# A change to a kernel

A Trainium2 kernel in raw Bass. Each change is traced through the code before it is run; then its result is given, and at the end why.

## The inputs

From the reference program:

~~~python
kernel_name = 'mk_gps_d1_gnn_r8_819f4f'
~~~

The reference program's inputs, by name, type and shape:

~~~text
x: float32 [6250, 256]
src: int32 [100000]
dst: int32 [100000]
L0_gnn_Wq: float32 [256, 256]
L0_gnn_Wk: float32 [256, 256]
L0_gnn_Wv: float32 [256, 256]
L0_gnn_Wo: float32 [256, 256]
L0_gnn_gamma: float32 [256]
L0_gnn_beta: float32 [256]
L0_mix_Wqkv: float32 [256, 768]
L0_mix_Wout: float32 [256, 256]
L0_mix_gamma: float32 [256]
L0_ffn_attention_mask: float32 [8, 1, 1, 512]
L0_ffn_wr: float32 [256, 1]
L0_ffn_br: float32 [1]
L0_ffn_w1: float32 [256, 1024]
L0_ffn_b1: float32 [1024]
L0_ffn_w2: float32 [1024, 256]
L0_ffn_b2: float32 [256]
~~~

## The kernel

This version passes the check below. Parts that the changes do not touch are left out, as marked.

~~~python
from contextlib import ExitStack
import numpy as np
import concourse.bass as bass
from concourse import mybir
F32 = mybir.dt.float32
BF16 = mybir.dt.bfloat16
I32 = mybir.dt.int32
ALU = mybir.AluOpType
ACT = mybir.ActivationFunctionType
AX = mybir.AxisListType.X
P = 128
N, D = 6250, 256
E = 100000
HEADS, DH = 8, 32
FF = 4 * D
NB = -(-N // P)
NLAST = N - (NB - 1) * P
TILES = -(-E // P)
ELAST = E - (TILES - 1) * P
GROUP = 16
QUADS = GROUP // 4
STEPS = -(-(TILES + NB - 1) // GROUP) * GROUP
TURNS = STEPS // GROUP
SROWS = -(-STEPS // P)
SALL = SROWS * P
SCALE = float(DH) ** -0.5
KEEP = max(1, N // 2) - 1
EPS = 1e-5
# ... lines 29 to 40 stand in the diff
    def now(self):
        v = self.base + self.n
        return v if self.turn is None else self.turn * self.per + v
    def inc(self, ins):
        ins.then_inc(self.sem, 1)
        self.n += 1
    def wait(self):
        self.eng.wait_ge(self.sem, self.now())
    def link(self, ins):
        self.inc(ins)
        self.wait()
# ... lines 52 to 59 left out
    def __init__(self, region, at=0):
        self.region, self.at = region, at
# ... lines 62 to 70 left out
        self.first = isinstance(i, int) and self.k < 1
# ... lines 72 to 80 left out
def ds(start, size):
    return bass.ds(start, size)
def need(eng, sem, value):
    if not isinstance(value, int) or value > 0:
        eng.wait_ge(sem, value)
def step_values(nc, m, engine, table, at, n, top):
    return nc.values_load_multi_w_load_instructions(
        m.TAB[table:table + 1, ds(at, n)], engines=bass.OrderedEngineSet([engine]), min_val=0, max_val=top,
        skip_runtime_bounds_check_because="made from a sum of NB - 1 comparisons")[1]
def setup_phase(nc, m, a):
    X = m.ring[:, 0:NB * D].rearrange("p (b c) -> p b c", b=NB)
    take = Carver(m.work)
    by_step = lambda v: v.rearrange("p (r e) -> p r e", r=SROWS)
# ... lines 94 to 100 stand in the diff
    PADI = take(P, I32)
    PASSED = take(SROWS * NB).rearrange("p (r b) -> p r b", r=SROWS)
    DROW, SROW, KEY, MASK, MASK2 = (by_step(take(SROWS * P)) for _ in range(5))
    DINT, SINT = (by_step(take(SROWS * P, I32)) for _ in range(2))
    RELB = by_step(take(SROWS * P // 2, BF16))
# ... lines 106 to 119 left out
    with ExitStack() as ctx:
        sem = lambda n: m.sem(n)
        PT = ctx.enter_context(nc.psum_tensor("PT", [P, 4, 512], F32))
        PC = ctx.enter_context(nc.psum_tensor("PC", [P, 512], F32))
        w_in, e_in, rows_in, end_set, end_in = (sem(n) for n in ("w_in", "e_in", "rows_in", "end_set", "end_in"))
        x_in = [sem(f"x_in{k}") for k in range(PARTS)]
        made, chain, counted, stat_var, stat_std = (sem(n) for n in (
# ... lines 127 to 135 left out
        def _(sp):
# ... lines 137 to 177 left out
        def _(pool):
# ... lines 179 to 210 left out
        def _(act):
# ... lines 212 to 221 left out
            mix = a.L0_mix_Wqkv.rearrange("(k p) n -> p k n", p=P)
# ... lines 223 to 242 left out
        def _(pe):
# ... lines 244 to 256 left out
        def _(dve):
# ... lines 258 to 263 left out
            dve.wait_ge(made, 3)
# ... lines 265 to 267 left out
            nc.vector.tensor_reduce(CUT, BELOW.rearrange("p r b -> p b r"), AX, ALU.add).then_inc(counted, 1)
            dve.wait_ge(counted, 2)
            t.link(nc.vector.tensor_tensor(CUT, PC[:, 0:NB], BLK, ALU.add))
            t.link(nc.vector.tensor_tensor(PASSED, last1(SID).broadcast_to(wide), block_row(CUT), ALU.is_ge))
            t.link(nc.vector.tensor_reduce(BF, PASSED[:, :, 1:NB], AX, ALU.add))
            t.link(nc.vector.tensor_tensor(TF, SID, BF, ALU.subtract))
# ... lines 274 to 287 stand in the diff
            t.link(nc.vector.tensor_scalar(HIGHI, PI, 4, None, ALU.arith_shift_right))
            t.inc(nc.vector.tensor_copy(LOW, LOWI))
# ... lines 290 to 298 left out
            nc.vector.tensor_copy(TABI[0:TABS * SROWS, :], PC[0:TABS * SROWS, P:2 * P]).then_inc(tab_made, 1)
# ... lines 300 to 303 left out
            t.wait()
# ... lines 305 to 349 left out
            t.link(nc.vector.reciprocal(m.rstd[:, :], m.rstd[:, :]))
def projection_phase(nc, m, a):
# ... lines 352 to 358 stand in the diff
    DIAG = take(D).rearrange("p (k c) -> p k c", k=2)
    with ExitStack() as ctx:
        sem = lambda n: m.sem(n)
        pair_sem = lambda n: [m.sem(f"{n}{u}") for u in range(2)]
        PX = ctx.enter_context(nc.psum_tensor("PX", [P, 2, 512], F32))
        PP = ctx.enter_context(nc.psum_tensor("PP", [P, 2, 6 * D], F32))
        xn_made, turned, xt_made, done = (sem(n) for n in ("p_xn", "p_turned", "p_xt", "p_done"))
# ... lines 366 to 372 stand in the diff
        def _(sp):
            def step(i, u):
                c = At(i, u)
                if c.real:
                    sp.wait_ge(xn_made, c.b + 1)
                    sp.dma_start(m.xn_d[ds(c.b * P, P), :], XN[:, c.u, :]).then_inc(xn_out[c.u], 16)
                    sp.wait_ge(xb_made, c.b + 1)
                    sp.dma_start(m.xb_d[ds(c.b * P, P), :], XB[:, c.u, :]).then_inc(xb_out[c.u], 16)
# ... lines 381 to 386 stand in the diff
                    sp.dma_start(m.mk_d[ds(c.b * P, P), :], MK[:, c.u, :]).then_inc(mix_out[c.u], 16)
                c = At(i, u, 3)
                if c.real:
                    sp.wait_ge(q_made, c.b + 1)
                    sp.dma_start(m.qs_d[ds(c.b * P, P), :], QM[:, c.u, :]).then_inc(qs_out[c.u], 16)
# ... lines 392 to 400 left out
        def _(pool):
            def step(i, u):
                c = At(i, u)
                if c.real:
                    if not c.first:
                        pool.wait_ge(xb_out[c.u], c.k * 16)
                    nc.gpsimd.tensor_tensor(XB[:, c.u, :], X[:, ds(c.b * D, D)], m.rows[:, 1, :], ALU.add).then_inc(xb_made, 1)
            staged(pool, step, 0)
        @block.scalar
        def _(act):
            def step(i, u):
                c = At(i, u)
                if c.real:
                    act.wait_ge(turned, c.b + 1)
                    need(act, done, c.b - 1)
                    nc.scalar.activation(XT[:, c.u, :, :], PX[:, c.u, 0:D].rearrange("p (k t) -> p k t", k=2),
                                         ACT.Copy).then_inc(xt_made, 1)
                c = At(i, u, 1)
                if c.real:
                    act.wait_ge(done, c.b + 1)
                    if not c.first:
                        act.wait_ge(mix_out[c.u], c.k * 32)
                    nc.scalar.activation(MV[:, c.u, :], PP[:, c.u, 4 * D:5 * D], ACT.Copy).then_inc(mv_copied, 1)
# ... lines 424 to 430 stand in the diff
                if c.real:
                    act.wait_ge(q_sub, c.b + 1)
                    nc.scalar.activation(QM[:, c.u, :], QM[:, c.u, :], ACT.Exp).then_inc(q_exp, 1)
            staged(act, step, 3)
        @block.tensor
        def _(pe):
            def step(i, u):
                c = At(i, u)
                if c.real:
                    pe.wait_ge(xn_made, c.b + 1)
                    for k in range(2):
                        ins = nc.tensor.transpose(PX[:, c.u, k * P:(k + 1) * P], XN[:, c.u, k * P:(k + 1) * P], m.ident[:, :])
                    ins.then_inc(turned, 1)
                c = At(i, u, 1)
                if c.real:
# ... lines 446 to 448 left out
                    for g in range(3):
                        for k in range(2):
                            ins = nc.tensor.matmul(PP[:, c.u, g * 512:(g + 1) * 512], XT[:, c.u, k, :],
# ... lines 452 to 455 left out
            for k in range(2):
                ins = nc.tensor.transpose(PX[:, 0, k * P:(k + 1) * P], TOP[:, k * P:(k + 1) * P], m.ident[:, :])
            ins.then_inc(top_turned, 1)
            pe.wait_ge(diag_made, 2)
            for k in range(2):
                ins = nc.tensor.matmul(PX[:, 1, k * P:(k + 1) * P], m.ones[:, :], DIAG[:, k, :], start=True, stop=True)
            ins.then_inc(spread, 1)
        @block.vector
        def _(dve):
# ... lines 465 to 467 left out
            def step(i, u):
                c = At(i, u)
                if c.real:
# ... lines 471 to 473 left out
                    nc.vector.tensor_scalar(XN[:, c.u, :], X[:, ds(c.b * D, D)], m.stat[:, ds(c.b, 1), 0], m.rstd[:, ds(c.b, 1)],
                                            ALU.subtract, ALU.mult).then_inc(xn_made, 1)
# ... lines 476 to 483 left out
                if c.real:
# ... lines 485 to 487 left out
                    t.link(nc.vector.tensor_reduce(QR[:, 0, :], q, AX, ALU.max))
                    if not c.first:
                        dve.wait_ge(qs_out[c.u], c.k * 16)
                    nc.vector.tensor_tensor(head(QM[:, c.u, :]), q, over(QR[:, 0, :]), ALU.subtract).then_inc(q_sub, 1)
                    dve.wait_ge(mk_copied, c.b + 1)
# ... lines 493 to 498 stand in the diff
            with dve.Fori(2, NB // 2) as i:
                t.enter(i - 2, 6)
# ... lines 501 to 511 left out
def edge_phase(nc, m, a):
    RING = m.ring.rearrange("p (s c) -> p s c", s=SLOTS)
    take = Carver(m.work)
    spare = Carver(m.WP.rearrange("p k n -> p (k n)"))
    OHT = take(2 * 8 * P).rearrange("p (h j e) -> p h j e", h=2, j=8)
    OH = take(2 * 8 * P).rearrange("p (h j n) -> p h j n", h=2, j=8)
    REL = take(8 * P, BF16).rearrange("p (h j e) -> p h j e", h=2, j=8)
# ... lines 519 to 525 stand in the diff
    RAW, YM, FACTOR = take(4), take(HEADS), take(HEADS)
    TOPS = take(8).rearrange("p (u k) -> p u k", u=2)
# ... lines 528 to 534 stand in the diff
    MIX = NB
# ... lines 536 to 546 stand in the diff
        kv_in = [sem(f"e_kv{k}") for k in range(2 * QUADS)]
        chunk_in = [sem(f"e_chunk{u}") for u in range(2)]
        q_out, mulled, scored, v_mulled, hot = (sem(n) for n in ("e_q", "e_mulled", "e_scored", "e_vmulled", "e_hot"))
        sc_turned, ends_made, ends_spread, subbed, exped, ex_turned = (sem(n) for n in (
            "e_scturned", "e_ends", "e_spread", "e_sub", "e_exp", "e_exturned"))
# ... lines 552 to 558 stand in the diff
        block = ctx.enter_context(nc.Block())
        def turns(eng, turn):
            for i in range(4):
                turn(i, i % 2)
            with eng.Fori(2, MIX // 2) as k:
                for u in range(2):
                    turn(k * 2 + u, u)
            for i in range(MIX // 2 * 2, TURNS + 2):
                turn(i, i % 2)
        def at_most(i, last):
# ... lines 569 to 574 stand in the diff
            return i * (per // 2) + (per - per // 2 * u)
        @block.sync
        def _(sp):
            def load_rel(i, h):
                sp.dma_start(REL[:, h, :, :], m.rel_rows[ds(i * GROUP + 8 * h, 8), :].rearrange("(o s) e -> o s e", o=1)
                             .broadcast_to([P, 8, P])).then_inc(rel_in[h], 16)
# ... lines 581 to 604 stand in the diff
            nc.gpsimd.memset(SAME, 0.0).then_inc(same, 1)
            for g in range(P // DH):
                pool.wait_ge(same, g + 1)
                nc.gpsimd.memset(SAME[g * DH:(g + 1) * DH, g * DH:(g + 1) * DH], 1.0).then_inc(same, 1)
            def turn(i, u):
                if at_most(i, TURNS - 1):
                    pool.wait_ge(idx_made[u], use(i, u, 2))
                    for q in range(QUADS):
                        if at_least(i, 2):
                            pool.wait_ge(v_mulled, i * 4 + (q - 7))
                        pool.sem_inc(passed, 1)
                        for j in range(4 * q, 4 * q + 4):
                            nc.gpsimd.indirect_dma_start(
# ... lines 618 to 627 stand in the diff
        def _(act):
            def index(i, u):
# ... lines 630 to 721 stand in the diff
                nc.tensor.matmul(PS_END, m.same_head[:, :], ENDS.rearrange("p e x -> p (e x)"),
                                 start=True, stop=True).then_inc(ends_spread, 1)
            def turn_weights(c, u):
                pe.wait_ge(exped, c + 1)
                nc.tensor.transpose(PS_EX, EXI[:, 0:P], m.ident[:, :]).then_inc(ex_turned, 1)
            def turn_factor(c, u):
# ... lines 728 to 769 stand in the diff
                ins = nc.tensor.transpose(PQ[:, 0, k * P:(k + 1) * P], CTX[:, k, :], m.ident[:, :])
            ins.then_inc(ctx_turned, 1)
            pe.wait_ge(ctxt_made, 1)
            for k in range(2):
                ins = nc.tensor.matmul(PQ[:, 1, k * D:(k + 1) * D], CTXT[:, k, :], m.Wout[:, k, :], start=True, stop=True)
            ins.then_inc(m_made, 1)
        @block.vector
        def _(dve):
            def hots_t(i, h):
                dve.wait_ge(rel_in[h], i * 16 + 16)
                need(dve, q_out, i * 4 + (2 * h - 2))
                nc.vector.tensor_scalar(OHT[:, h, :, :], REL[:, h, :, :], m.iota_col[:, 0:1], None,
                                        ALU.is_equal).then_inc(hot_t[h], 1)
            def hots(c, h):
                need(dve, stepped, c * GROUP + (8 * h - 8))
                nc.vector.tensor_tensor(OH[:, h, :, :], m.iota_row[:, :].rearrange("p (o n) -> p o n", o=1).broadcast_to([P, 8, P]),
                                        m.REL[:, ds(c * GROUP + 8 * h, 8)].rearrange("p (j o) -> p j o", o=1).broadcast_to([P, 8, P]),
                                        ALU.is_equal).then_inc(hot, 1)
            def multiply(i, u, q):
# ... lines 789 to 791 left out
                nc.vector.tensor_tensor(PR[:, q % 2, :, :], PQ[:, q % 2, :].rearrange("p (j c) -> p j c", j=4),
                                        quad(u, q)[:, :, 0:D], ALU.mult).then_inc(mulled, 1)
            def add_up(i, u, q):
                dve.wait_ge(mulled, i * 4 + (q + 1))
                if q == 0:
                    need(dve, sc_turned, i - 1)
                nc.vector.tensor_reduce(SC[:, u, :].rearrange("p (h j) -> p j h", h=HEADS)[:, 4 * q:4 * q + 4, :],
                                        PR[:, q % 2, :, :].rearrange("p j (h d) -> p j h d", d=DH), AX, ALU.add).then_inc(scored, 1)
# ... lines 800 to 808 stand in the diff
                cut = CT[:, u, CUT0:CUT0 + P + 1]
                t.link(nc.vector.tensor_tensor_scan(TOP, cut[:, 0:P], PS_SC, -BIG, ALU.add, ALU.max))
                t.link(nc.vector.tensor_tensor_scan(TOP[:, ::-1], cut[:, 1:P + 1][:, ::-1], TOP[:, ::-1], -BIG, ALU.add, ALU.max))
                nc.vector.tensor_tensor(ENDS, m.diag[:, :].rearrange("p (o x) -> p o x", o=1).broadcast_to([P, 2, GROUP]),
                                        TOP[:, 0:P:P - 1].rearrange("p (e o) -> p e o", o=1).broadcast_to([P, 2, GROUP]),
                                        ALU.mult).then_inc(ends_made, 1)
            def whole_top(t, c, u):
# ... lines 816 to 829 left out
                t.inc(nc.vector.tensor_tensor(EXI[:, 0:P], PS_SC, TOP, ALU.subtract))
                t.wait()
                dve.sem_inc(subbed, 1)
            def keep_alpha(c):
                dve.wait_ge(exped, c + 1)
# ... lines 835 to 845 stand in the diff
            def turn(i, u):
# ... lines 847 to 865 stand in the diff
                if soft:
                    whole_top(t, c, v)
# ... lines 868 to 889 stand in the diff
            for i in range(4):
                turn(i, i % 2)
            with dve.Fori(2, MIX // 2) as k:
                t.enter(k - 2, 18)
                for u in range(2):
                    turn(k * 2 + u, u)
# ... lines 896 to 903 stand in the diff
            dve.wait_ge(same, P // DH + 1)
            for k in range(2):
                nc.vector.scalar_tensor_tensor(out=CTX[:, k, :], in0=SUM[:, k, 0:P], scalar=RDEN[:, k:k + 1], in1=SAME,
# ... lines 907 to 911 left out
def output_phase(nc, m, a):
    X2 = m.ring[:, 0:NB * D]
    take = Carver(m.work)
    pair = lambda n: take(2 * n).rearrange("p (u c) -> p u c", u=2)
    NI, QI, XB, AI, YG, ZG, BASE = (pair(D) for _ in range(7))
    ATQ = pair(2 * D)
# ... lines 918 to 920 left out
    WM, MEAN = take(2 * D).rearrange("p (k c) -> p k c", k=2), take(2)
    with ExitStack() as ctx:
        sem = lambda n: m.sem(n)
        pair_sem = lambda n: [m.sem(f"{n}{u}") for u in range(2)]
        PT = ctx.enter_context(nc.psum_tensor("POT", [P, 2, 512], F32))
        PO = ctx.enter_context(nc.psum_tensor("POO", [P, 2, 512], F32))
# ... lines 927 to 936 left out
        def _(sp):
# ... lines 938 to 970 left out
        def _(act):
# ... lines 972 to 1006 left out
        def _(pe):
            def step(i, u):
                c = At(i, u)
                if c.real:
# ... lines 1011 to 1015 left out
                    for k in range(2):
                        ins = nc.tensor.transpose(PT[:, c.u, k * P:(k + 1) * P], AI[:, c.u, k * P:(k + 1) * P], m.ident[:, :])
# ... lines 1018 to 1026 left out
                    for k in range(2):
                        ins = nc.tensor.matmul(PO[:, c.u, D:2 * D], ATQ[:, c.u, D + k * P:D + (k + 1) * P], WM[:, k, :],
# ... lines 1029 to 1032 left out
        def _(dve):
# ... lines 1034 to 1095 left out
def feed_forward_phase(nc, m, a):
    KT = -(-KEEP // P)
# ... lines 1098 to 1101 left out
    take, spot = Carver(m.ring), Carver(m.work)
    HOT = take(NB * P).rearrange("p (b q) -> p b q", b=NB)
    LIST = take(NB * 2 * KT).rearrange("p (b k t) -> p b k t", b=NB, k=2)
    XG, BG, TMP, RES = (take(4 * D).rearrange("p (b c) -> p b c", b=4) for _ in range(4))
    W1 = spot(2 * FF).rearrange("p (k n) -> p k n", k=2)
    W2 = spot(2 * FF).rearrange("p (c n) -> p c n", c=8)
    HT = m.work[:, 4096:4096 + 8 * 512].rearrange("p (c t) -> p c t", c=8)
    XT = m.work[:, 4096 + 4096:4096 + 4096 + 1024].rearrange("p (k t) -> p k t", k=2)
    S = [m.work[:, 4096 + 5120 + 64 * k:4096 + 5120 + 64 * k + NB] for k in range(9)]
# ... lines 1111 to 1118 left out
    with ExitStack() as ctx:
        sem = lambda n: m.sem(n)
        PH = ctx.enter_context(nc.psum_tensor("PFH", [P, 4, 512], F32))
        PY = ctx.enter_context(nc.psum_tensor("PFY", [P, 2, 512], F32))
        PX = ctx.enter_context(nc.psum_tensor("PFX", [P, 2, 512], F32))
        PS, PL = PX[:, 0, :], PX[:, 1, :]
# ... lines 1125 to 1157 left out
            def scatter(i, b, n):
                if b == 0:
                    pool.wait_ge(iz, i + 1)
                pool.wait_ge(done, i * 4 + b + 1)
                pool.sem_inc(passed, 1)
                nc.gpsimd.indirect_dma_start(
                    out=a.out[:, :], out_offset=bass.IndirectOffsetOnAxis(ap=IS[0:n, b:b + 1], axis=0),
                    in_=RES[0:n, b, :], in_offset=None).then_inc(out_done[b], 16)
# ... lines 1166 to 1204 left out
        def _(pe):
# ... lines 1206 to 1221 left out
            def turn(i, n):
                for b in range(n):
                    pe.wait_ge(x_in[b], (i + 1) * 16)
                    for k in range(2):
                        ins = nc.tensor.transpose(PX[:, k, b * P:(b + 1) * P], XG[:, b, k * P:(k + 1) * P], m.ident[:, :])
                ins.then_inc(x_turned, 1)
            def hidden(i, n, first):
                pe.wait_ge(x_copied, i * 2 + 2)
                for c in range(8):
                    if c >= 4 or not first:
                        pe.wait_ge(h_act, i * 8 + c - 3)
                    for k in range(2):
                        ins = nc.tensor.matmul(PH[:, c % 4, 0:n], W1[:, k, c * P:(c + 1) * P], XT[:, k, 0:n],
                                               start=(k == 0), stop=(k == 1))
                    ins.then_inc(h_made, 1)
            def out(i, n, first):
                pe.wait_ge(h_act, i * 8 + 8)
                for b in range(n):
                    if b >= 2 or not first:
                        pe.wait_ge(y_taken, i * 4 + b - 1)
                    for c in range(8):
                        ins = nc.tensor.matmul(PY[:, b % 2, 0:D], HT[:, c, b * P:(b + 1) * P], W2[:, c, :],
# ... lines 1244 to 1261 left out
        def _(dve):
# ... lines 1263 to 1378 left out
def build_program(nc, a):
    m = Mem()
# ... lines 1381 to 1387 stand in the diff
        m.rows = sb("row_vectors", [P, 5, D])
        m.REL, m.SRC = sb("relative", [P, STEPS]), sb("source", [P, STEPS])
        m.IDX = sb("index", [P, SLOTS], I32)
        m.TAB = sb("step_tables", [TABS, SALL], I32)
# ... lines 1392 to 1396 left out
        m.weight = sb("weight", [P, NB])
        m.TOPB = sb("mix_k_top", [P, D])
        dram = lambda n, shape, dt=F32: nc.dram_tensor(n, shape, dt, kind="Internal").ap()
        m.dst_rows, m.src_rows = dram("dst_rows", [TILES, P], I32), dram("src_rows", [TILES, P], I32)
# ... lines 1401 to 1407 stand in the diff
            used = []
            m.sem = lambda name: used.append(nc.alloc_semaphore(name)) or used[-1]
# ... lines 1410 to 1428 left out
~~~

## The check

Each version is built for the chip and then run in the instruction-level simulator with its race detector on. The run must end, and the outputs must be finite and agree with the reference within bounds. A version can fail by a data race, a semaphore race, a deadlock, NaN or inf, wrong values, a read of memory that it has not written, or a refusal by the build. The simulator fills memory that was never written with NaN and refuses most reads of bytes that still belong to an earlier tile.

## Change 1, to the kernel above

~~~diff
--- before.py
+++ after.py
@@ -29,12 +29,15 @@
 BIG = 1e30
 HW = DH + 1
 AW = HEADS * HW
+KVW = D + AW
 SLOTS = 2 * GROUP
 BANK = 512
 MARK = 300
 CUT0, EQ0, EQC0, XA0, CW = 0, P + 1, P + 129, P + 136, 2 * P + 136
-TAB_Q, TAB_OPEN, TAB_NEXT, TAB_SHUT, TAB_SLOT = range(5)
-TABS = 5
+TAB_Q, TAB_OPEN, TAB_SHUT = range(3)
+TABS = 3
+A_EXP, A_COPY = 5, 7
+P_END, P_EX, P_F, P_CTX = (0, 2), (1, 2), (2, 0), (3, 3)
 class Tally:
     def __init__(self, eng, sem):
         self.eng, self.sem, self.base, self.n, self.turn, self.per = eng, sem, 0, 0, None, 0
@@ -94,7 +97,8 @@
     ENDI, ENDF = take(SROWS, I32), take(SROWS)
     BELOW = take(SROWS * NB).rearrange("p (r b) -> p r b", r=SROWS)
     CUT, BLK, START = take(NB), take(NB), take(NB)
-    SID, BF, TF, OFF, HALF = (take(SROWS) for _ in range(5))
+    SID, BF, TF, OFF = (take(SROWS) for _ in range(4))
+    THIRD = [take(SROWS) for _ in range(3)]
     TI = take(SROWS, I32)
     TABF = take(TABS * SROWS).rearrange("p (k r) -> p k r", k=TABS)
     TABI = take(P, I32)
@@ -274,14 +278,18 @@
             t.link(nc.vector.tensor_scalar(OFF, TF, float(TILES - 1), 4.0 * NB * P, ALU.is_gt, ALU.mult))
             t.link(nc.vector.tensor_scalar(TF, TF, float(TILES - 1), None, ALU.min))
             nc.vector.tensor_copy(TI, TF).then_inc(tiles_known, 1)
-            t.inc(nc.vector.tensor_reduce(HALF, PASSED[:, :, 2:NB:2], AX, ALU.add))
+            for k in range(3):
+                t.inc(nc.vector.tensor_reduce(THIRD[k], PASSED[:, :, 3 - k:NB:3], AX, ALU.add))
             t.link(nc.vector.scalar_tensor_tensor(out=OFF, in0=BF, scalar=float(-P), in1=OFF, op0=ALU.mult, op1=ALU.add))
-            t.link(nc.vector.scalar_tensor_tensor(out=HALF, in0=HALF, scalar=-2.0, in1=BF, op0=ALU.mult, op1=ALU.add))
+            for k in range(3):
+                t.link(nc.vector.scalar_tensor_tensor(out=THIRD[k], in0=THIRD[k], scalar=-3.0, in1=BF, op0=ALU.mult, op1=ALU.add))
             t.inc(nc.vector.tensor_scalar(TABF[:, TAB_Q, :], BF, 1.0, float(AW), ALU.add, ALU.mult))
-            t.inc(nc.vector.tensor_scalar(TABF[:, TAB_OPEN, :], HALF, float(BANK), None, ALU.mult))
-            t.inc(nc.vector.tensor_scalar(TABF[:, TAB_NEXT, :], HALF, float(-BANK), float(BANK + MARK), ALU.mult, ALU.add))
-            t.inc(nc.vector.tensor_scalar(TABF[:, TAB_SHUT, :], HALF, float(-BANK), float(BANK), ALU.mult, ALU.add))
-            t.link(nc.vector.tensor_scalar(TABF[:, TAB_SLOT, :], BF, float(AW), None, ALU.mult))
+            t.inc(nc.vector.tensor_scalar(THIRD[1], THIRD[1], 1.0, 4.0, ALU.add, ALU.mult))
+            t.inc(nc.vector.tensor_scalar(THIRD[2], THIRD[2], 2.0, None, ALU.add))
+            t.wait()
+            t.inc(nc.vector.tensor_tensor(TABF[:, TAB_OPEN, :], THIRD[0], THIRD[1], ALU.add))
+            t.link(nc.vector.scalar_tensor_tensor(out=TABF[:, TAB_SHUT, :], in0=BF, scalar=4.0 * AW, in1=THIRD[2],
+                                                  op0=ALU.mult, op1=ALU.add))
             dve.sem_inc(tab_known, 1)
             dve.wait_ge(made, 12)
             t.inc(nc.vector.tensor_scalar(LOWI, PI, GROUP - 1, None, ALU.bitwise_and))
@@ -352,7 +360,7 @@
     X = m.ring[:, 0:NB * D]
     take = Carver(m.work)
     pair = lambda n: take(2 * n).rearrange("p (u c) -> p u c", u=2)
-    XN, MK, MV, QM, XB, KV = (pair(n) for n in (D, D, D, D, D, 2 * D))
+    XN, MK, MV, QM, XB, KV = (pair(n) for n in (D, D, D, D, D, KVW))
     XT = pair(D).rearrange("p u (k t) -> p u k t", k=2)
     QR = take(2 * HEADS).rearrange("p (s h) -> p s h", s=2)
     TOP, TOPT = take(D), take(2)
@@ -366,7 +374,7 @@
         mv_copied, kv_copied, mk_copied, maxed = (sem(n) for n in ("p_mv", "p_kv", "p_mk", "p_max"))
         q_sub, q_exp, q_made = (sem(n) for n in ("p_qsub", "p_qexp", "p_qmade"))
         xn_out, xb_out, kv_out, mix_out, qs_out = (pair_sem(n) for n in ("p_xno", "p_xbo", "p_kvo", "p_mixo", "p_qso"))
-        xb_made = sem("p_xb")
+        xb_made, ones_set = sem("p_xb"), sem("p_ones")
         chain, top_turned, diag_made, spread = (m.sem(n) for n in ("p_chain", "p_topt", "p_diag", "p_spread"))
         block = ctx.enter_context(nc.Block())
         @block.sync
@@ -381,6 +389,8 @@
                 c = At(i, u, 1)
                 if c.real:
                     sp.wait_ge(kv_copied, c.b + 1)
+                    if c.first:
+                        sp.wait_ge(ones_set, 1)
                     sp.dma_start(m.kv_d[ds(c.b * P, P), :], KV[:, c.u, :]).then_inc(kv_out[c.u], 16)
                     sp.wait_ge(mk_copied, c.b + 1)
                     sp.dma_start(m.mv_d[ds(c.b * P, P), :], MV[:, c.u, :]).then_inc(mix_out[c.u], 16)
@@ -424,7 +434,9 @@
                     nc.scalar.activation(m.QA[:, ds(c.b * AW + AW, D)], PP[:, c.u, 0:D], ACT.Copy)
                     if not c.first:
                         act.wait_ge(kv_out[c.u], c.k * 16)
-                    nc.scalar.activation(KV[:, c.u, :], PP[:, c.u, D:3 * D], ACT.Copy).then_inc(kv_copied, 1)
+                    nc.scalar.activation(KV[:, c.u, 0:D], PP[:, c.u, D:2 * D], ACT.Copy)
+                    nc.scalar.activation(KV[:, c.u, D:KVW].rearrange("p (h w) -> p h w", w=HW)[:, :, 0:DH],
+                                         PP[:, c.u, 2 * D:3 * D].rearrange("p (h d) -> p h d", d=DH), ACT.Copy).then_inc(kv_copied, 1)
                     need(act, maxed, c.b - 1)
                     nc.scalar.activation(MK[:, c.u, :], PP[:, c.u, 3 * D:4 * D], ACT.Copy).then_inc(mk_copied, 1)
                 c = At(i, u, 2)
@@ -493,6 +505,7 @@
                     need(dve, maxed, c.b)
                     n = NLAST if isinstance(c.b, int) and c.b == NB - 1 else P
                     nc.vector.tensor_tensor(TOP[0:n, :], TOP[0:n, :], MK[0:n, c.u, :], ALU.max).then_inc(maxed, 1)
+            nc.vector.memset(KV[:, :, D:KVW].rearrange("p u (h w) -> p u h w", w=HW)[:, :, :, DH], 1.0).then_inc(ones_set, 1)
             t.link(nc.vector.memset(TOP, -BIG))
             for s in range(4):
                 step(s // 2, s % 2)
@@ -519,7 +532,7 @@
     PR = take(2 * 4 * D).rearrange("p (v j c) -> p v j c", v=2, j=4)
     WV = take(GROUP * AW).rearrange("p (j w) -> p j w", j=GROUP)
     SC = take(2 * P).rearrange("p (u r) -> p u r", u=2)
-    TOP = take(P)
+    TOP, EXT = take(P), take(P)
     EXI = take(P + 1)
     ENDS = take(2 * GROUP).rearrange("p (e x) -> p e x", e=2)
     SPREAD = take(4 * 2 * GROUP).rearrange("p (k x) -> p k x", k=4)
@@ -528,7 +541,7 @@
     ZERO = take(AW // 2, BF16)
     SAME, RDEN = take(P), take(2)
     CT = spare(2 * CW).rearrange("p (u w) -> p u w", u=2)
-    MK, KX = spare(D), spare(D)
+    MK, KX = spare(D), spare(2 * D).rearrange("p (u c) -> p u c", u=2)
     MV = spare(2 * P + 2).rearrange("p (k w) -> p k w", k=2)
     SUM = spare(2 * P + 2).rearrange("p (k w) -> p k w", k=2)
     CTX, CTXT = (spare(2 * P).rearrange("p (k c) -> p k c", k=2) for _ in range(2))
@@ -536,11 +549,10 @@
     with ExitStack() as ctx:
         sem = lambda n: m.sem(n)
         PQ = ctx.enter_context(nc.psum_tensor("PQ", [P, 2, 2 * BANK], F32))
-        PA = ctx.enter_context(nc.psum_tensor("PACC", [P, 2 * BANK], F32))
+        PA = ctx.enter_context(nc.psum_tensor("PACC", [P, 3 * BANK], F32))
         PS = ctx.enter_context(nc.psum_tensor("PSM", [P, BANK], F32))
-        PC = ctx.enter_context(nc.psum_tensor("PCX", [P, BANK], F32))
-        PS_SC, PS_END = PS[:, 0:P], PS[:, P:P + 2 * GROUP]
-        PS_EX, PS_F = PS[:, 160:160 + P], PS[:, 288:288 + HEADS]
+        PS_SC, PS_END, PS_F = PS[:, 0:P], PS[:, P:P + 2 * GROUP], PS[:, 160:160 + HEADS]
+        PS_EX, PS_CTX = PS_SC, PS[:, 168:168 + 2 * P + 2]
         rel_in = [sem(f"e_rel{h}") for h in range(2)]
         hot_t = [sem(f"e_hott{h}") for h in range(2)]
         idx_made = [sem(f"e_idx{u}") for u in range(2)]
@@ -552,7 +564,7 @@
         y_made, f_made, ex_copied, f_copied, rescaled = (sem(n) for n in (
             "e_y", "e_f", "e_excopied", "e_fcopied", "e_rescaled"))
         stepped, shut, zeroed, chain = (sem(n) for n in ("e_stepped", "e_shut", "e_zeroed", "e_chain"))
-        mk_in, mv_in, k_sub, k_exp, ctx_out = (sem(n) for n in ("e_mk", "e_mv", "e_ksub", "e_kexp", "e_ctx"))
+        mk_in, mv_in, k_sub, k_exp, ctx_out, summed = (sem(n) for n in ("e_mk", "e_mv", "e_ksub", "e_kexp", "e_ctx", "e_summed"))
         same, chain_c, ctx_made, ctx_turned, ctxt_made, m_made = (sem(n) for n in (
             "e_same", "e_chainc", "e_cm", "e_ct", "e_ctt", "e_m"))
         passed = sem("e_passed")
@@ -569,6 +581,8 @@
             return not isinstance(i, int) or i <= last
         def at_least(i, first):
             return not isinstance(i, int) or i >= first
+        def bank(v):
+            return nc.s_assert_within(v * BANK, 0, 2 * BANK, skip_runtime_bounds_check_because="made modulo 3")
         def quad(u, q):
             return RING[:, u * GROUP + 4 * q:u * GROUP + 4 * q + 4, :]
         def use(i, u, per):
@@ -581,24 +595,29 @@
             def load_chunk(i, u):
                 sp.dma_start(CT[:, u, :], m.chunk_d[ds(i * GROUP, GROUP), :].rearrange("(o j) w -> o j w", o=1)
                              .broadcast_to([HEADS, GROUP, CW])).then_inc(chunk_in[u], 16)
-            def load_mix(i):
+            def load_key(i):
                 sp.dma_start(MK, m.mk_d[ds(i * P, P), :]).then_inc(mk_in, 16)
+            def load_value(i):
                 sp.dma_start(MV[:, :, 0:P], m.mv_d[ds(i * P, P), :].rearrange("p (k c) -> p k c", k=2)).then_inc(mv_in, 16)
             def turn(i, u):
-                for h in range(2):
-                    if at_most(i, TURNS - 2):
+                if at_most(i, TURNS - 2):
+                    for h in range(2):
                         sp.wait_ge(hot_t[h], i + 1)
                         load_rel(i + 1, h)
+                if at_least(i, 1) and at_most(i, MIX - 1):
+                    sp.wait_ge(k_sub, i)
+                    load_key(i)
                 if at_least(i, 1) and at_most(i, TURNS - 2):
-                    need(sp, f_copied, i)
+                    sp.wait_ge(f_made, i)
                     load_chunk(i + 1, 1 - u)
-                if at_most(i, MIX - 2):
-                    sp.wait_ge(ctx_out, i + 1)
-                    load_mix(i + 1)
+                if at_least(i, 1) and at_most(i, MIX - 1):
+                    sp.wait_ge(ctx_out, i)
+                    load_value(i)
             for h in range(2):
                 load_rel(0, h)
                 load_chunk(h, h)
-            load_mix(0)
+            load_key(0)
+            load_value(0)
             turns(sp, turn)
         @block.gpsimd
         def _(pool):
@@ -618,10 +637,6 @@
                                 out=RING[:, u * GROUP + j, :], out_offset=None, in_=m.kv_d[:, :],
                                 in_offset=bass.IndirectOffsetOnAxis(ap=m.IDX[:, u * GROUP + j:u * GROUP + j + 1], axis=0)
                             ).then_inc(kv_in[u * QUADS + q], 16)
-                if at_most(i, MIX - 1):
-                    pool.wait_ge(mk_in, i * 16 + 16)
-                    need(pool, ctx_out, i)
-                    nc.gpsimd.tensor_tensor(KX, MK, m.TOPB[:, :], ALU.subtract).then_inc(k_sub, 1)
             pool.wait_ge(same, P // DH + 1)
             turns(pool, turn)
         @block.scalar
@@ -630,92 +645,96 @@
                 need(act, mulled, i * 4 - 4)
                 nc.scalar.activation(m.IDX[:, u * GROUP:(u + 1) * GROUP], m.SRC[:, ds(i * GROUP, GROUP)],
                                      ACT.Copy).then_inc(idx_made[u], 2)
-            def close(c, q, banks, slots):
-                for j in range(4):
-                    s = c * GROUP + (4 * q + j)
-                    need(act, stepped, s)
-                    nc.scalar.activation(m.QA[:, ds(slots[4 * (q % 2) + j], AW)], PA[:, ds(banks[4 * (q % 2) + j], AW)],
-                                         ACT.Copy).then_inc(shut, 1)
-            def tables(c, h):
-                return [step_values(nc, m, mybir.EngineType.Activation, table, c * GROUP + 8 * h, 8, top)
-                        for table, top in ((TAB_SHUT, BANK), (TAB_SLOT, (NB - 1) * AW))]
+            def ends_of(c, h):
+                return step_values(nc, m, mybir.EngineType.Activation, TAB_SHUT, c * GROUP + 8 * h, 8, NB * AW * 4)
+            def close(c, s, w):
+                need(act, stepped, c * GROUP + s)
+                need(act, shut, c * GROUP + s)
+                nc.scalar.activation(m.QA[:, ds(w // 4, AW)], PA[:, ds(bank(w % 4), AW)], ACT.Copy).then_inc(shut, 1)
             def turn(i, u):
+                late, soft = at_least(i, 2), at_least(i, 1) and at_most(i, TURNS)
+                c = i - 1
+                w = ends_of(i - 2, 1) if late else None
                 if at_most(i, TURNS - 2):
                     index(i + 1, 1 - u)
-                if at_least(i, 2):
-                    banks, slots = tables(i - 2, 1)
-                    close(i - 2, 2, banks, slots)
-                    close(i - 2, 3, banks, slots)
-                if at_least(i, 1) and at_most(i, TURNS):
-                    c = i - 1
+                if late:
+                    for s in range(A_EXP):
+                        close(i - 2, 8 + s, w[s])
+                if soft:
                     act.wait_ge(subbed, c + 1)
                     nc.scalar.activation(EXI, EXI, ACT.Exp, scale=SCALE).then_inc(exped, 1)
+                if at_least(i, 1) and at_most(i, MIX):
+                    act.wait_ge(k_sub, i)
+                    nc.scalar.activation(KX[:, 1 - u, :], KX[:, 1 - u, :], ACT.Exp).then_inc(k_exp, 1)
+                if late:
+                    for s in range(A_EXP, A_COPY):
+                        close(i - 2, 8 + s, w[s])
+                if soft:
                     act.wait_ge(ex_turned, c + 1)
-                    need(act, stepped, c * GROUP)
-                    nc.scalar.activation(WV.rearrange("p j (h w) -> p h j w", w=HW)[:, :, :, DH],
-                                         PS_EX.rearrange("p (h j) -> p h j", h=HEADS), ACT.Copy).then_inc(ex_copied, 1)
+                    need(act, v_mulled, c * 4)
+                    nc.scalar.activation(EXT, PS_EX, ACT.Copy).then_inc(ex_copied, 1)
+                if late:
+                    for s in range(A_COPY, 8):
+                        close(i - 2, 8 + s, w[s])
+                w = ends_of(c, 0) if soft else None
+                if soft:
                     act.wait_ge(f_made, c + 1)
                     need(act, rescaled, c)
                     nc.scalar.activation(FACTOR, PS_F, ACT.Copy).then_inc(f_copied, 1)
-                    banks, slots = tables(c, 0)
-                    close(c, 0, banks, slots)
-                if at_most(i, MIX - 1):
-                    act.wait_ge(k_sub, i + 1)
-                    nc.scalar.activation(KX, KX, ACT.Exp).then_inc(k_exp, 1)
-                if at_least(i, 1) and at_most(i, TURNS):
-                    close(i - 1, 1, banks, slots)
+                    for s in range(4):
+                        close(c, s, w[s])
+                if soft:
+                    for s in range(4, 8):
+                        close(c, s, w[s])
             index(0, 0)
             turns(act, turn)
             act.wait_ge(stepped, STEPS)
-            nc.scalar.activation(m.QA[:, NB * AW:(NB + 1) * AW], PA[:, (NB - 1) % 2 * BANK:(NB - 1) % 2 * BANK + AW],
+            act.wait_ge(shut, STEPS)
+            nc.scalar.activation(m.QA[:, NB * AW:(NB + 1) * AW], PA[:, (NB - 1) % 3 * BANK:(NB - 1) % 3 * BANK + AW],
                                  ACT.Copy).then_inc(shut, 1)
         @block.tensor
         def _(pe):
-            def expand(i, q, j, block_of):
+            def expand(i, q, j, start):
+                if j == 0:
+                    if q % 2 == 0:
+                        pe.wait_ge(hot_t[q // 2], i + 1)
+                    need(pe, mulled, i * 4 + (q - 1))
                 ins = nc.tensor.matmul(PQ[:, q % 2, j * D:(j + 1) * D], OHT[:, q // 2, 4 * (q % 2) + j, :],
-                                       m.QA[:, ds(block_of[4 * (q % 2) + j], D)], start=True, stop=True)
+                                       m.QA[:, ds(start, D)], start=True, stop=True)
                 if j == 3:
                     ins.then_inc(q_out, 1)
-            def begin_expand(i, q):
-                if q % 2 == 0:
-                    pe.wait_ge(hot_t[q // 2], i + 1)
-                need(pe, mulled, i * 4 + (q - 1))
-            def scatter(c, q, j, open_bank):
+            def scatter(c, q, j, v):
                 if j == 0:
                     pe.wait_ge(v_mulled, c * 4 + (q + 1))
                     if q % 2 == 0:
                         pe.wait_ge(hot, c * 2 + (q // 2 + 1))
                     if q == 0:
                         pe.wait_ge(rescaled, c + 1)
-                nc.tensor.matmul(PA[:, ds(open_bank[4 * (q % 2) + j], AW)], OH[:, q // 2, 4 * (q % 2) + j, :],
+                nc.tensor.matmul(PA[:, ds(bank(v % 4), AW)], OH[:, q // 2, 4 * (q % 2) + j, :],
                                  WV[:, 4 * q + j, :], start=False, stop=False, skip_group_check=True)
-            def mark(c, q, j, next_bank):
-                pe.wait_ge(shut, c * GROUP + (4 * q + j + 1))
-                nc.tensor.matmul(PA[:, ds(next_bank[4 * (q % 2) + j], 1)], ZERO[0:1, 0:P], ZERO[0:1, 0:1],
+            def mark(c, q, j, v):
+                need(pe, shut, c * GROUP + (4 * q + j))
+                nc.tensor.matmul(PA[:, ds(bank(v // 4) + MARK, 1)], ZERO[0:1, 0:P], ZERO[0:1, 0:1],
                                  start=True, stop=True, skip_group_check=True).then_inc(stepped, 1)
-            def values(table, s, h, top):
-                return step_values(nc, m, mybir.EngineType.PE, table, s * GROUP + 8 * h, 8, top)
-            def slot(grow, block_of, sums, open_bank, next_bank, then=None, later=None):
+            def rows_of(i, h):
+                return step_values(nc, m, mybir.EngineType.PE, TAB_Q, i * GROUP + 8 * h, 8, NB * AW)
+            def banks_of(c, h):
+                return step_values(nc, m, mybir.EngineType.PE, TAB_OPEN, c * GROUP + 8 * h, 8, 10)
+            def slot(grow, sums, at, to, extra):
                 if grow:
-                    begin_expand(*grow)
-                    expand(*grow, 0, block_of)
-                if then:
-                    then()
-                if later:
-                    if grow:
-                        expand(*grow, 1, block_of)
-                    later()
+                    expand(*grow, 0, at[0])
                 for j in range(4):
+                    if j in extra:
+                        extra[j]()
                     if sums:
-                        scatter(*sums, j, open_bank)
-                    k = j + 2 if later else j + 1
-                    if grow and k < 4:
-                        expand(*grow, k, block_of)
+                        scatter(*sums, j, to[j])
+                    if grow and j < 3:
+                        expand(*grow, j + 1, at[j + 1])
                     if sums:
-                        mark(*sums, j, next_bank)
+                        mark(*sums, j, to[j])
             def turn_scores(c, u):
                 pe.wait_ge(scored, c * 4 + 4)
-                need(pe, f_copied, c)
+                need(pe, summed, min(c, MIX) if isinstance(c, int) else c)
                 nc.tensor.transpose(PS_SC, SC[:, u, :], m.ident[:, :]).then_inc(sc_turned, 1)
             def spread_ends(c):
                 pe.wait_ge(ends_made, c + 1)
@@ -728,42 +747,48 @@
                 pe.wait_ge(y_made, c + 1)
                 pe.wait_ge(ex_copied, c + 1)
                 nc.tensor.matmul(PS_F, CT[:, u, XA0:XA0 + P], YM, start=True, stop=True).then_inc(f_made, 1)
-            def context(i):
+            def context(i, u):
                 n = NLAST if isinstance(i, int) and i == MIX - 1 else P
                 pe.wait_ge(k_exp, i + 1)
                 pe.wait_ge(mv_in, i * 16 + 16)
+                pe.wait_ge(f_copied, i + 1)
                 for k in range(2):
-                    ins = nc.tensor.matmul(PC[:, k * (P + 1):(k + 1) * (P + 1)], KX[0:n, k * P:(k + 1) * P], MV[0:n, k, :],
-                                           start=(isinstance(i, int) and i == 0 and k == 0), stop=False, skip_group_check=True)
+                    ins = nc.tensor.matmul(PS_CTX[:, k * (P + 1):(k + 1) * (P + 1)], KX[0:n, u, k * P:(k + 1) * P], MV[0:n, k, :],
+                                           start=True, stop=True)
                 ins.then_inc(ctx_out, 1)
             def turn(i, u):
-                k_part = at_most(i, TURNS - 1)
+                k_part, more = at_most(i, TURNS - 1), at_most(i, TURNS - 2)
                 late, soft = at_least(i, 2), at_least(i, 1) and at_most(i, TURNS)
-                block_of = values(TAB_Q, i, 1, NB * AW) if k_part else None
-                open_bank = values(TAB_OPEN, i - 2, 1, BANK) if late else None
-                next_bank = values(TAB_NEXT, i - 2, 1, BANK + MARK) if late else None
-                slot((i, 2) if k_part else None, block_of, (i - 2, 2) if late else None, open_bank, next_bank,
-                     (lambda: turn_scores(i - 1, 1 - u)) if soft else None)
-                slot((i, 3) if k_part else None, block_of, (i - 2, 3) if late else None, open_bank, next_bank,
-                     (lambda: spread_ends(i - 1)) if soft else None)
-                more = at_most(i, TURNS - 2)
-                block_of = values(TAB_Q, i + 1, 0, NB * AW) if more else None
-                open_bank = values(TAB_OPEN, i - 1, 0, BANK) if soft else None
-                next_bank = values(TAB_NEXT, i - 1, 0, BANK + MARK) if soft else None
-                slot((i + 1, 0) if more else None, block_of, (i - 1, 0) if soft else None, open_bank, next_bank,
-                     (lambda: turn_weights(i - 1, 1 - u)) if soft else None,
-                     (lambda: turn_factor(i - 1, 1 - u)) if soft else None)
-                slot((i + 1, 1) if more else None, block_of, (i - 1, 1) if soft else None, open_bank, next_bank,
-                     (lambda: context(i)) if at_most(i, MIX - 1) else None)
+                mix = at_least(i, 1) and at_most(i, MIX)
+                c, v = i - 1, 1 - u
+                grow = [(i, 2), (i, 3)] if k_part else [None, None]
+                grow += [(i + 1, 0), (i + 1, 1)] if more else [None, None]
+                sums = [(i - 2, 2), (i - 2, 3)] if late else [None, None]
+                sums += [(c, 0), (c, 1)] if soft else [None, None]
+                extra = [{}, {}, {}, {}]
+                at = rows_of(i, 1) if k_part else None
+                to = banks_of(i - 2, 1) if late else None
+                if soft:
+                    turn_scores(c, v)
+                    extra[P_END[0]][P_END[1]] = lambda: spread_ends(c)
+                    extra[P_EX[0]][P_EX[1]] = lambda: turn_weights(c, v)
+                    extra[P_F[0]][P_F[1]] = lambda: turn_factor(c, v)
+                if mix:
+                    extra[P_CTX[0]][P_CTX[1]] = lambda: context(c, v)
+                slot(grow[0], sums[0], at and at[0:4], to and to[0:4], extra[0])
+                at2 = rows_of(i + 1, 0) if more else None
+                slot(grow[1], sums[1], at and at[4:8], to and to[4:8], extra[1])
+                to2 = banks_of(c, 0) if soft else None
+                slot(grow[2], sums[2], at2 and at2[0:4], to2 and to2[0:4], extra[2])
+                slot(grow[3], sums[3], at2 and at2[4:8], to2 and to2[4:8], extra[3])
             pe.wait_ge(zeroed, 1)
-            for k in range(2):
+            for k in range(3):
                 nc.tensor.matmul(PA[:, k * BANK:k * BANK + AW], ZERO[0:1, 0:P], ZERO[0:1, 0:AW], start=True, stop=False,
                                  skip_group_check=True)
-            block_of = values(TAB_Q, 0, 0, NB * AW)
+            at = rows_of(0, 0)
             for q in range(2):
-                begin_expand(0, q)
                 for j in range(4):
-                    expand(0, q, j, block_of)
+                    expand(0, q, j, at[4 * q + j])
             turns(pe, turn)
             pe.wait_ge(ctx_made, 2)
             for k in range(2):
@@ -800,9 +825,18 @@
             def weigh(c, u, q):
                 dve.wait_ge(ex_copied, c + 1)
                 need(dve, stepped, c * GROUP + (4 * q + 4 - GROUP))
-                w = WV[:, 4 * q:4 * q + 4, :].rearrange("p j (h w) -> p j h w", w=HW)
-                nc.vector.tensor_tensor(w[:, :, :, 0:DH], quad(u, q)[:, :, D:2 * D].rearrange("p j (h d) -> p j h d", d=DH),
-                                        w[:, :, :, DH:HW].broadcast_to([P, 4, HEADS, DH]), ALU.mult).then_inc(v_mulled, 1)
+                nc.vector.tensor_tensor(WV[:, 4 * q:4 * q + 4, :].rearrange("p j (h w) -> p j h w", w=HW),
+                                        quad(u, q)[:, :, D:KVW].rearrange("p j (h w) -> p j h w", w=HW),
+                                        EXT.rearrange("p (h j o) -> p j h o", h=HEADS, o=1)[:, 4 * q:4 * q + 4, :, :]
+                                        .broadcast_to([P, 4, HEADS, HW]), ALU.mult).then_inc(v_mulled, 1)
+            def context_key(i, u):
+                dve.wait_ge(mk_in, i * 16 + 16)
+                need(dve, ctx_out, i - 1)
+                nc.vector.tensor_tensor(KX[:, u, :], MK, m.TOPB[:, :], ALU.subtract).then_inc(k_sub, 1)
+            def context_sum(i):
+                dve.wait_ge(ctx_out, i + 1)
+                need(dve, summed, i)
+                nc.vector.tensor_tensor(SUM, SUM, PS_CTX.rearrange("p (k w) -> p k w", k=2), ALU.add).then_inc(summed, 1)
             def local_top(t, c, u):
                 dve.wait_ge(sc_turned, c + 1)
                 dve.wait_ge(chunk_in[u], use(c, u, 16))
@@ -835,11 +869,12 @@
                 need(dve, f_made, c)
                 nc.vector.scalar_tensor_tensor(out=YM, in0=m.pick[:, 0, :], scalar=EXI[:, P:P + 1], in1=m.pick[:, 1, :],
                                                op0=ALU.mult, op1=ALU.add).then_inc(y_made, 1)
-            def rescale(c):
+            def open_bank(c):
+                return step_values(nc, m, mybir.EngineType.DVE, TAB_OPEN, c * GROUP, 1, 10)[0]
+            def rescale(c, v):
                 dve.wait_ge(f_copied, c + 1)
                 need(dve, stepped, c * GROUP)
-                bank = step_values(nc, m, mybir.EngineType.DVE, TAB_OPEN, c * GROUP, 1, BANK)[0]
-                live = PA[:, ds(bank, AW)].rearrange("p (h w) -> p h w", w=HW)
+                live = PA[:, ds(bank(v % 4), AW)].rearrange("p (h w) -> p h w", w=HW)
                 nc.vector.tensor_tensor(live, live, FACTOR.rearrange("p (h o) -> p h o", o=1).broadcast_to([P, HEADS, HW]),
                                         ALU.mult).then_inc(rescaled, 1)
             t = Tally(dve, chain)
@@ -847,19 +882,13 @@
                 k_part, more = at_most(i, TURNS - 1), at_most(i, TURNS - 2)
                 late, soft = at_least(i, 2), at_least(i, 1) and at_most(i, TURNS)
                 c, v = i - 1, 1 - u
+                mix = at_least(i, 1) and at_most(i, MIX)
                 if k_part:
                     multiply(i, u, 0)
                 if soft:
-                    add_up(c, v, 3)
-                if late:
-                    weigh(i - 2, u, 2)
-                if more:
-                    hots_t(i + 1, 0)
+                    local_top(t, c, v)
                 if k_part:
                     multiply(i, u, 1)
-                if soft:
-                    local_top(t, c, v)
-                if k_part:
                     add_up(i, u, 0)
                 if late:
                     weigh(i - 2, u, 3)
@@ -868,22 +897,33 @@
                 if k_part:
                     multiply(i, u, 2)
                     add_up(i, u, 1)
+                if more:
+                    hots_t(i + 1, 0)
                 if soft:
+                    opened = open_bank(c)
+                    hots(c, 0)
                     keep_alpha(c)
-                    hots(c, 0)
-                    rescale(c)
                     weigh(c, v, 0)
+                    rescale(c, opened)
                 if k_part:
                     multiply(i, u, 3)
                     add_up(i, u, 2)
                 if soft:
                     weigh(c, v, 1)
+                    hots(c, 1)
+                if k_part:
+                    add_up(i, u, 3)
+                if soft:
+                    weigh(c, v, 2)
                 if more:
                     hots_t(i + 1, 1)
-                if soft:
-                    hots(c, 1)
+                if at_most(i, MIX - 1):
+                    context_key(i, u)
+                if mix:
+                    context_sum(c)
             nc.vector.memset(ZERO, 0.0).then_inc(zeroed, 1)
             t.inc(nc.vector.memset(TOPS, 0.0))
+            t.inc(nc.vector.memset(SUM, 0.0))
             t.link(nc.vector.memset(MV[:, :, P], 1.0))
             hots_t(0, 0)
             hots_t(0, 1)
@@ -896,8 +936,7 @@
                 t.leave(MIX // 2 - 2)
             for i in range(MIX // 2 * 2, TURNS + 2):
                 turn(i, i % 2)
-            dve.wait_ge(ctx_out, MIX)
-            t.link(nc.vector.tensor_copy(SUM, PC[:, 0:2 * P + 2].rearrange("p (k w) -> p k w", k=2)))
+            dve.wait_ge(summed, MIX)
             for k in range(2):
                 t.inc(nc.vector.reciprocal(RDEN[:, k:k + 1], SUM[:, k, P:P + 1]))
             t.wait()
@@ -1381,7 +1420,7 @@
     with ExitStack() as ctx:
         sb = lambda n, shape, dt=F32: ctx.enter_context(nc.sbuf_tensor(n, shape, dt))
         m.QA = sb("block_rows", [P, (NB + 1) * AW])
-        m.ring = sb("ring", [P, SLOTS * 2 * D])
+        m.ring = sb("ring", [P, SLOTS * KVW])
         m.work = sb("work", [P, 12800])
         m.WP = sb("w_project", [P, 2, 6 * D])
         m.Wo, m.Wout, m.Wmix = sb("w_o", [P, 2, D]), sb("w_out", [P, 2, D]), sb("w_mix", [P, 2, D])
@@ -1401,7 +1440,7 @@
         m.rel_rows = dram("rel_rows", [STEPS, P], BF16)
         m.ends_d, m.chunk_d = dram("row_ends", [SALL + 1, 3]), dram("chunk_tables", [SALL, CW])
         m.tab_d = dram("step_tables_d", [TABS * SROWS, P], I32)
-        m.kv_d = dram("kv_rows", [NB * P, 2 * D])
+        m.kv_d = dram("kv_rows", [NB * P, KVW])
         m.mk_d, m.mv_d, m.xn_d, m.xb_d, m.qs_d, m.xn2_d = (dram(n, [NB * P, D]) for n in (
             "mix_k_rows", "mix_v_rows", "xn_rows", "xb_rows", "mix_q_rows", "xn2_rows"))
         for phase in (setup_phase, projection_phase, edge_phase, output_phase, feed_forward_phase):
~~~

### Trace

Step 1, hunks in order.
- Constants: KVW = 256 + 264 = 520; tables drop from 5 to 3; slot positions P_END, P_EX, P_F, P_CTX are named.
- Setup: HALF becomes THIRD[0..2]; TABF rows are rewritten.
- Projection: KV widens to KVW; `ones_set` gates the first `kv_d` stores; the KV copy is split in two.
- Edge buffers: EXT added, KX doubled, PA gets 3 banks, PCX goes; PS_EX aliases PS_SC; PS_CTX sits at PS 168..425.
- Sync: key and value loads split, with waits on `k_sub`, `f_made`, `ctx_out`.
- Pool loses the KX subtraction, which moves to DVE.
- ACT and PE are reordered; `shut` waits change; DVE gains `context_key`, `context_sum`, a full-width `weigh` and a new turn order.
- Ring and `kv_d` widen to KVW.

Step 2, space. PSUM: PQ 4 banks, PA 3, PS 1, eight in all. PS ends at 168+258 = 426 < 512. Edge `work`: 2048+2048+1024+2048+4224+256+128+128+129+32+128+20+8+132+128+2 = 12483 of 12800. Spare in WP: 784+256+512+258+258+512 = 2580 of 3072. The printed SBUF tensors plus TOPB and weight come to 205444 bytes against about 208 KiB usable; lines 1392 to 1396 are left out, so the total stays open, with growth of 1024 bytes. THIRD adds 14 words and TABF gives back 14.

Step 3, do the tables decode? PASSED[1..NB-1] is taken as a prefix of ones: CUT adds BLK, whose making is left out. THIRD[0] counts b = 3,6,..., giving BF mod 3. THIRD[1] counts 2,5,..., giving ((BF+1) mod 3)-1, then 4·((BF+1) mod 3). THIRD[2] gives (BF+2) mod 3. TAB_OPEN is 4, 9, 2 for BF = 0, 1, 2, at most 9 of 10. TAB_SHUT at BF = 48 is 50688+2, under 51744. `w // 4` is BF·264 and `w % 4` is the previous bank. Dependent DVE operations are separated by `t.link` or `t.wait`. The decode holds.

Step 4, accumulation banks. In block BF, scatter writes bank BF%3, mark clears (BF+1)%3, close reads (BF+2)%3. Can a close of step s meet the next mark? On a change of block at s+1, mark hits (BF+2)%3, the bank close(s) reads; `need(pe, shut, c * GROUP + (4 * q + j))` demands s+1 closes, so close(s) is done. close(s+1) then reads bank BF%3, after `stepped` ≥ s+1. The Trainium skill's PSUM page says a start matmul clears the bits of the whole bank, not the data, so the first scatter of a block overwrites. Bank 2 read at BF = 0 was zeroed by `for k in range(3)`. Rescale touches bank B; only close(16c) can be live, on B-1. No shared bank is found.

Step 5, bank PS, the crowded one. Any unordered pair of accesses by two different engines here can raise the bank collision which that page describes. Order in turn i, c = i-1: scores transpose; DVE scan; `ends_made`; spread; whole_top reads; `subbed`; exp; `exped`; weights transpose; ACT copies EXT; `ex_copied`; factor matmul; ACT copies FACTOR; `f_copied`; context matmuls; `context_sum`; `summed`. The next scores transpose waits `summed` ≥ c, which covers contexts 0..c-1. TILES = 782, STEPS = 832, TURNS = 52, MIX = 49. For c = 50 there was no context at c = 49, so does anything wait for the FACTOR read? Scatter (49,0) waits `rescaled` ≥ 50, and rescale waits `f_copied` ≥ 50. That closes it. Overwriting PS_SC with PS_EX follows `exped`, after the subtraction read it.

Step 6, context data. DVE turn i writes KX[u] after `ctx_out` ≥ i-1; ACT turn i+1 exponentiates the same half after `k_sub` ≥ i+1; PE uses it after `k_exp` ≥ i+1. load_key(i) waits `k_sub` ≥ i, load_value(i) waits `ctx_out` ≥ i. SUM is zeroed before the chain wait, then added 49 times, each after `summed` ≥ i; the last context uses 106 rows, because i = 49 lies outside the loop. One PSUM operand only, on VectorE: legal.

Step 7, deadlock, middle turn i. Turn i of PE starts with `scored` 4c+4 and `summed` c, both from DVE turn i-1. expand(i,2) needs `mulled` 4i+1, DVE's first act. local_top then needs the transpose, already issued. spread_ends at slot 0, j = 2, needs only marks 8 and 9 before it. ACT closes 8 to 12, then waits `subbed`; close 12 needs mark 11, which precedes PE's wait on `exped` before scatter 14. Mark 13 needs 13 closes: present. ACT then does 13 and 14 (mark 13 is done), copies EXT after `v_mulled` 4c (weigh(i-2,3), before whole_top), closes 15. expand(i+1,0) needs hots_t(i+1,0) and `mulled` 4i+3, both ahead of keep_alpha on DVE. turn_factor, FACTOR copy, rescale, scatter follow. expand(i+1,1) needs multiply(i,3), which follows rescale but needs nothing later of PE than slot 1. context_sum, last on DVE, needs slot 3, whose waits are weigh(c,1), `k_exp` and `f_copied`. No cycle.

Step 8, ends of the run. Turn 0 has no soft or late part; `need` skips zeros at c = 0. Turn 52 handles c = 51 and turn 53 its steps 8 to 15, with weigh(51,3) there; ACT closes all eight. The final copy reads bank 48%3 = 0 after `stepped` 832.

Step 9, sync. load_chunk now waits `f_made` i, not `f_copied`; CT half 1-u was last read by that matmul, and the DVE readers precede `subbed`. rel loads for i+1 wait hot_t ≥ i+1 from DVE turn i-1. Sync turn i-1 ends on `ctx_out` i-1, available in PE turn i-1.

Step 10, weigh and the ones. EXT is overwritten only after `v_mulled` 4c. Weigh writes all 33 columns; the ones column supplies the weight itself. It is set by memset before the first stores, `c.first` covering both halves, and ACT never writes it. The first KV copy carries no increment; `kv_copied` rides on the second, and the PSUM page gives ScalarE's queue as strict FIFO, as the QA copy also relies on. Ring reuse waits `v_mulled` 4i+q-7, which matches weigh(i-2,q).

Step 11, remaining counts. PR: add_up(q) precedes multiply(q+2) in the new order, and add_up(i,3) precedes the next turn's multiply 1. Chain increments per turn in the printed lines are unchanged; the enter and leave bodies are left out, as is whether `s_assert_within` accepts these expressions. PE holds 24 table values at once, as before.

Step 12, forecast. No fault was followed to a failure. The riskiest access is the shared PS bank, closed by `need(pe, summed, min(c, MIX) if isinstance(c, int) else c)` with `pe.wait_ge(f_copied, i + 1)`. Residual risk lies in unseen lines and in how the builder treats the register arithmetic. The version is expected to pass.

Verdict before the run: it passes the check (chance of passing: 80 in 100).

### Result

The version passed the check. It also gave the right result on a Trainium2 chip.

## Why change 1 passed

A near version failed with a data race:

~~~text
RaceCondition: Single-core race (core 0)
WRITE(block_rows) without proper synchronization with prior op WRITE(block_rows) which is Activation instruction #373, but this WRITE is only synchronized with Activation instructions through #372.
Prior Instruction I-1949 : ACT Activation out=[dt.float32@block_rows_set:R[Activation_tmp_1947][[13200, 128], [1, 264]]] in=[dt.float32@PACC_set:R[Activation_tmp_1941][[1536, 128], [1, 264]], 0, 1, 0] func=ActivationFunctionType.Copy  update:S[e_shut]++1
[cut]
~~~

From that version to this one:

~~~diff
--- before.py
+++ after.py
@@ -37,6 +37,6 @@
 TAB_Q, TAB_OPEN, TAB_SHUT = range(3)
 TABS = 3
-A_EXP, A_COPY = 2, 6
-P_END, P_EX, P_F, P_CTX = (0, 2), (1, 2), (2, 0), (3, 2)
+A_EXP, A_COPY = 5, 7
+P_END, P_EX, P_F, P_CTX = (0, 2), (1, 2), (2, 0), (3, 3)
 class Tally:
     def __init__(self, eng, sem):
@@ -602,6 +602,10 @@
             def turn(i, u):
                 if at_most(i, TURNS - 2):
-                    sp.wait_ge(hot_t[0], i + 1)
-                    load_rel(i + 1, 0)
+                    for h in range(2):
+                        sp.wait_ge(hot_t[h], i + 1)
+                        load_rel(i + 1, h)
+                if at_least(i, 1) and at_most(i, MIX - 1):
+                    sp.wait_ge(k_sub, i)
+                    load_key(i)
                 if at_least(i, 1) and at_most(i, TURNS - 2):
                     sp.wait_ge(f_made, i)
@@ -610,10 +614,4 @@
                     sp.wait_ge(ctx_out, i)
                     load_value(i)
-                if at_most(i, TURNS - 2):
-                    sp.wait_ge(hot_t[1], i + 1)
-                    load_rel(i + 1, 1)
-                if at_most(i, MIX - 2):
-                    sp.wait_ge(k_sub, i + 1)
-                    load_key(i + 1)
             for h in range(2):
                 load_rel(0, h)
@@ -652,4 +650,5 @@
             def close(c, s, w):
                 need(act, stepped, c * GROUP + s)
+                need(act, shut, c * GROUP + s)
                 nc.scalar.activation(m.QA[:, ds(w // 4, AW)], PA[:, ds(bank(w % 4), AW)], ACT.Copy).then_inc(shut, 1)
             def turn(i, u):
@@ -691,4 +690,5 @@
             turns(act, turn)
             act.wait_ge(stepped, STEPS)
+            act.wait_ge(shut, STEPS)
             nc.scalar.activation(m.QA[:, NB * AW:(NB + 1) * AW], PA[:, (NB - 1) % 3 * BANK:(NB - 1) % 3 * BANK + AW],
                                  ACT.Copy).then_inc(shut, 1)
@@ -916,10 +916,10 @@
                 if soft:
                     weigh(c, v, 2)
-                if mix:
-                    context_sum(c)
                 if more:
                     hots_t(i + 1, 1)
                 if at_most(i, MIX - 1):
                     context_key(i, u)
+                if mix:
+                    context_sum(c)
             nc.vector.memset(ZERO, 0.0).then_inc(zeroed, 1)
             t.inc(nc.vector.memset(TOPS, 0.0))
~~~

The weak place is `close`. TAB_SHUT gives every step of block BF the same destination `w // 4` = BF·264 in `m.QA`, so consecutive ACT copies overwrite the same row.

Change 1 relaxes `mark`: step s now waits for `shut` ≥ s, where the kernel before the change waited for s+1. `close` of step s waits for `stepped` ≥ s, so mark s-1 has run, but that proves only `shut` ≥ s-1: copies 0 to s-2 are finished and copy s-1 is not.

`need(act, shut, c * GROUP + s)` supplies the missing count. Before the change, `stepped` ≥ s itself implied s finished copies.

The near version lacks that line. Its message reports a `block_rows` write against Activation instruction #373, a PACC-to-`block_rows` copy that increments `e_shut`, synchronized only through #372: exactly one short. The second write is not named; the next `close` is likely. The added final `shut` wait guards row 49, which the last copies to row 48 do not overlap.

The rule comes from the message and the code: issue order on ACT is not accepted as completion. The skill pages call that queue strict FIFO and state a same-engine hazard for Vector. The race's effect on a chip was not run; the passing version also ran correctly on one.

The trace in hindsight. The forecast was right, but the deciding risk was not closed. Step 4 quoted the relaxed mark wait and checked PA banks, yet never examined successive `close` writes to one QA row; `need(act, shut, c * GROUP + s)` is not quoted anywhere. Step 12 ranked the PS bank as riskiest instead.

Step 2 is false: "come to 205444 bytes". The printed tensors with TOPB and weight come to 205700. Step 7's list of slot 3's waits is incomplete: it leaves out `mv_in` and the `shut` counts of the marks, though neither makes a cycle.

Step 3 rested on the left-out making of BLK, step 2 on left-out allocations, and step 11 on unseen Tally bodies and the builder's treatment of `s_assert_within`. The pass settles the build and space doubts, and that these gave no failure in the check.

To carry over. When a change loosens a cross-engine wait by one, recount what the returning semaphore still proves for successive writes on the first engine to one address, and look for a direct wait on that engine's own completion count.
